# A change to a kernel

A Trainium2 kernel in raw Bass. Each change is traced through the code before it is run; then its result is given, and at the end why.

## The inputs

From the reference program:

~~~python
kernel_name = 'mk_xattn_seq_d4_seqx_r4_43d468'
~~~

The reference program's inputs, by name, type and shape:

~~~text
x: float32 [32, 112, 256]
ctx_1024: float32 [32, 375, 256]
L0_xattn_wq: float32 [1024, 256]
L0_xattn_wk: float32 [256, 256]
L0_xattn_wv: float32 [256, 256]
L0_xattn_wo: float32 [256, 1024]
L0_xattn_gq: float32 [256]
L0_xattn_gkv: float32 [256]
L1_xattn_ln1_g: float32 [256]
L1_xattn_ln1_b: float32 [256]
L1_xattn_ln2_g: float32 [256]
L1_xattn_ln2_b: float32 [256]
L1_xattn_ln3_g: float32 [256]
L1_xattn_ln3_b: float32 [256]
L1_xattn_a1_wq: float32 [256, 256]
L1_xattn_a1_wk: float32 [256, 256]
L1_xattn_a1_wv: float32 [256, 256]
L1_xattn_a1_wo: float32 [256, 256]
L1_xattn_a1_bo: float32 [256]
L1_xattn_a2_wq: float32 [256, 256]
L1_xattn_a2_wk: float32 [256, 256]
L1_xattn_a2_wv: float32 [256, 256]
L1_xattn_a2_wo: float32 [256, 256]
L1_xattn_a2_bo: float32 [256]
L1_xattn_ff_w1: float32 [256, 2048]
L1_xattn_ff_b1: float32 [2048]
L1_xattn_ff_w2: float32 [1024, 256]
L1_xattn_ff_b2: float32 [256]
L1_xattn_d_q1: float32 [1]
L1_xattn_d_k1: float32 [1]
L1_xattn_d_v1: float32 [1]
L1_xattn_d_w1: float32 [1]
L1_xattn_d_q2: float32 [1]
L1_xattn_d_k2: float32 [1]
L1_xattn_d_v2: float32 [1]
L1_xattn_d_w2: float32 [1]
L2_xattn_ln1_w: float32 [256]
L2_xattn_ln1_b: float32 [256]
L2_xattn_ln2_w: float32 [256]
L2_xattn_ln2_b: float32 [256]
L2_xattn_Wq: float32 [16, 64, 256]
L2_xattn_Wk: float32 [16, 64, 256]
L2_xattn_Wv: float32 [16, 64, 256]
L2_xattn_Wproj: float32 [256, 1024]
L2_xattn_bproj: float32 [256]
L2_xattn_W1: float32 [1024, 256]
L2_xattn_b1: float32 [1024]
L2_xattn_W2: float32 [256, 1024]
L2_xattn_b2: float32 [256]
L3_xattn_mq_w: float32 [16, 256, 16]
L3_xattn_mq_b: float32 [16, 16]
L3_xattn_mk_w: float32 [16, 256, 16]
L3_xattn_mk_b: float32 [16, 16]
L3_xattn_mv_w: float32 [16, 256, 16]
L3_xattn_mv_b: float32 [16, 16]
L3_xattn_m_proj_w: float32 [256, 256]
L3_xattn_m_proj_b: float32 [256]
L3_xattn_cq_w: float32 [16, 256, 16]
L3_xattn_cq_b: float32 [16, 16]
L3_xattn_ck_w: float32 [16, 256, 16]
L3_xattn_ck_b: float32 [16, 16]
L3_xattn_cv_w: float32 [16, 256, 16]
L3_xattn_cv_b: float32 [16, 16]
L3_xattn_c_proj_w: float32 [256, 256]
L3_xattn_c_proj_b: float32 [256]
L3_xattn_f_w1: float32 [256, 1024]
L3_xattn_f_b1: float32 [1024]
L3_xattn_f_w2: float32 [1024, 256]
L3_xattn_f_b2: float32 [256]
L3_xattn_ln1_g: float32 [256]
L3_xattn_ln1_b: float32 [256]
L3_xattn_ln2_g: float32 [256]
L3_xattn_ln2_b: float32 [256]
L3_xattn_ln3_g: float32 [256]
L3_xattn_ln3_b: float32 [256]
~~~

## The kernel

This version passes the check below. Parts that the changes do not touch are left out, as marked.

~~~python
from contextlib import ExitStack
from dataclasses import dataclass
import numpy as np
import concourse.bass as bass
from concourse import mybir
ALU = mybir.AluOpType
ACT = mybir.ActivationFunctionType
AX = mybir.AxisListType.X
F32 = mybir.dt.float32
BF16 = mybir.dt.bfloat16
U16 = mybir.dt.uint16
P = 128
B, S, T, D = 32, 112, 375, 256
PER = 2
STREAMS = B // PER
N = PER * S
KC = D // P
H = 16
EPS = 1e-5
ROUND = 12582912.0
HIDE = -1e30
CHUNKS = 3
# ... lines 23 to 31 stand in the diff
XS = 5
HS = 3
# ... lines 34 to 40 stand in the diff
WEIGHTS = [
    {"q": (KC, 1024), "k": (KC, 256), "v": (KC, 256), "o": (8, 256)},
    {"q": (KC, 256), "k": (KC, 256), "v": (KC, 256), "o": (KC, 256),
     "q2": (KC, 256), "k2": (KC, 256), "v2": (KC, 256), "o2": (KC, 256),
     "f1": (KC, 2048), "f2": (8, 256)},
    {"q": (KC, 1024), "k": (KC, 1024), "v": (KC, 1024), "o": (8, 256), "f1": (KC, 1024), "f2": (8, 256)},
    {"q": (KC, 256), "k": (KC, 256), "v": (KC, 256), "o": (KC, 256),
     "q2": (KC, 256), "k2": (KC, 256), "v2": (KC, 256), "o2": (KC, 256),
# ... lines 49 to 88 left out
QUANTISED = ("q", "q2", "k", "k2", "ck", "v", "cv")
# ... lines 90 to 109 left out
class Job:
# ... lines 111 to 115 left out
    by: str
    of: object = None
    index: int = -1
    nth: int = 0
# ... lines 120 to 127 stand in the diff
    layer: int
    s: int
    n: int
def mm(n, count):
    return count * n / 600.0
class Step:
    def __init__(self, kind, x, by, cost, pos):
        self.kind, self.x, self.by, self.cost, self.pos = kind, x, by, cost, pos
        self.then, self.left, self.end = [], 0, None
class Plan:
    def __init__(self):
        self.octets, self.pairs, self.units, self.jobs, self.norms = [], [], [], [], []
        self.at, self.steps = {}, {}
        self.place_attention()
        for layer in range(4):
# ... lines 143 to 146 left out
        for step in list(self.steps.values()):
# ... lines 148 to 152 left out
    def octet(self, layer, attn, s, b, half):
# ... lines 154 to 156 left out
    def pair(self, o):
        k = 2 * len(o.pairs)
        us = tuple(Unit(len(self.units) + i, o, k + i) for i in range(2))
        self.units += us
        self.pairs.append(Pair(len(self.pairs), o, us))
        o.pairs += (self.pairs[-1],)
    def place_attention(self):
        for layer in range(4):
            for s in range(STREAMS):
                cross = [(layer, "cross", s, b, half) for b in (2 * s, 2 * s + 1) for half in range(2)]
# ... lines 167 to 170 left out
                    own = [(layer, "self", s + 1, b, 0) for b in (2 * s + 2, 2 * s + 3)] if s < STREAMS - 1 else []
                    places = (0, 1)
                for i, o in enumerate(cross):
                    o = self.octet(*o)
# ... lines 175 to 188 stand in the diff
            for i, u in enumerate(p.units):
                if o.layer != 1 and not self.in_words(o):
                    self.turn_of[u] = self.job(p.index + lag + 0.1 * i, "turn", o.layer, o.s, o.b, 0, "VA", u)
# ... lines 192 to 207 stand in the diff
        return [o for o in self.octets if (o.layer, o.attn, o.s) == (layer, attn, s)]
    def span(self, layer, attn, s):
        os = self.octets_of(layer, attn, s)
        return os[0].pairs[0].index, os[-1].pairs[-1].index + 1
    def first(self, layer, b, half):
        return [o for o in self.octets if (o.layer, o.attn, o.b, o.half) == (layer, "cross", b, half)][0].pairs[0].index
    def job(self, pos, kind, layer, s, b, m, by, of=None):
        j = Job(kind, layer, s, b, m, by, of)
        j.pos = pos
# ... lines 217 to 219 left out
    def row(self, start, end, items):
        for i, (kind, layer, s, b, m, by) in enumerate(items):
            self.job(start + (end - start) * i / max(1, len(items) - 1), kind, layer, s, b, m, by)
# ... lines 223 to 228 left out
    def context(self, layer, b):
# ... lines 230 to 240 left out
        else:
            by = "A" if layer == 1 else "VA"
            self.row(c - (4.5 if layer == 3 and b == 0 else 7.5), c - 1.0, [("ck", layer, s, b, m, by) for m in range(2)]
                     + [("cv", layer, s, b, m, by) for m in range(2)])
    def wide(self, layer, s):
        c, e = self.span(layer, "cross", s)
        early = 3 if layer == 0 else 0
        self.norm(c - 13.5, c - 12.3 + early, layer, s, 0)
# ... lines 249 to 255 stand in the diff
            self.row(e + 15.5, e + 17.0, [("f2", layer, s, 0, m, "V") for m in range(KC)])
    def narrow(self, layer, s):
        a, z = self.span(layer, "self", s)
        by = "A" if layer == 1 else "VA"
        self.norm(a - 12.5, a - 11.3, layer, s, 0)
        late = 5.5 if layer == 3 and s == 0 else 0
        self.row(a - 9.5 + late, a - 2.3 + late / 5.5, [(kind, layer, s, 0, m, by) for kind in "kq" for m in range(KC)]
# ... lines 263 to 278 left out
    def number(self):
# ... lines 280 to 286 left out
        rounded = sorted((j for j in self.jobs if j.layer == 1 and j.kind in QUANTISED), key=lambda j: j.pos)
        for i, j in enumerate(rounded):
            j.place = i
        self.rounded = rounded
# ... lines 291 to 305 left out
        if j.kind in ("mean", "var"):
# ... lines 307 to 315 left out
        if j.kind in ("o", "f2", "o2"):
# ... lines 317 to 334 left out
    def clip_cost(self, j):
        return {"q": 0.75, "q2": 0.75, "k": 0.4, "ck": 0.4, "v": 0.5}.get(j.kind, 1.1 if j.m == 0 else 0.55)
    def add(self, kind, x, by, cost, pos):
        self.steps[kind, x] = Step(kind, x, by, cost, pos)
    def list_steps(self):
        for p in self.pairs:
            own, q = p.octet.attn == "self", p.octet.layer == 1
            o_ = p.octet
            scores = (0.3 if not own else 0.45) if q else (0.83 if not own else 1.2)
            if self.lead(p) is p:
                self.add("scores", p, "T", scores * (1.1 if o_.layer in (1, 3) and o_.layer in QUADS else 2 if o_.layer in QUADS else 1), p.index)
            self.add("max", p, "V", 1.12 if own else 0.96, p.index + 0.3)
            self.add("exp", p, "A", (3.5 if own else 1.32) + (0.32 if q else 0), p.index + 0.5)
            self.add("invert", p, "V", 0.17, p.index + 0.9)
# ... lines 349 to 357 stand in the diff
        for j in self.jobs:
            self.add("job", j, "T", self.tensor_cost(j), j.pos)
# ... lines 360 to 366 stand in the diff
                self.add("fold", n, "G", 0.5, self.mean_of[n].pos - 0.4)
            self.add("square", n, "A", 0.58, j.pos - 0.8)
            if n.layer != 1:
                self.add("foldsq", n, "G", 0.5, j.pos - 0.4)
            self.add("scale", n, "V", 0.95, j.pos + 0.4)
            if n.layer:
                self.add("bias", n, "A", 0.95, j.pos + 0.6)
# ... lines 374 to 381 left out
        for layer in range(4):
# ... lines 383 to 408 left out
        for layer in (1, 3):
# ... lines 410 to 416 left out
    def before(self, kind, x):
# ... lines 418 to 428 left out
        elif kind == "exp":
            yield "max", x
            if x.index >= ES // 2:
                if self.pairs[x.index - ES // 2].octet.layer == 1:
                    yield "eight", self.pairs[x.index - ES // 2]
                elif self.in_words(self.pairs[x.index - ES // 2].octet):
                    yield "split", self.pairs[x.index - ES // 2]
                else:
                    for u in self.pairs[x.index - ES // 2].units:
# ... lines 438 to 444 stand in the diff
            for p in self.halves_before(x):
                yield "flip", p
        elif kind == "merge":
            yield "flip", x
            for o in self.probs_before(x.octet):
                yield "job", self.pv_of[o]
        elif kind == "flip" and self.in_words(x.octet):
# ... lines 452 to 533 left out
        layer = j.layer
# ... lines 535 to 561 left out
        elif j.kind in ("ck", "cv"):
# ... lines 563 to 602 left out
        layer, s = j.layer, j.s
# ... lines 604 to 609 left out
        elif j.kind in ("q", "q2"):
# ... lines 611 to 633 left out
        elif j.kind in ("f1", "up"):
# ... lines 635 to 663 left out
    def keys_user(self, layer, b, half=0):
        return {0: b, 1: 32 + b, 2: 64 + 2 * b + half, 3: 128 + b}[layer]
# ... lines 666 to 676 left out
    def keys_users(self, user):
        found = self.keys_octets(user - KS) if user >= KS else []
        if 64 <= user < 64 + KS:
            for s in range(13, 16):
                found = found + self.octets_of(1, "self", s)
        return found
    def own_keys_users(self, layer, s):
        found = self.octets_of(layer, "self", s - KS) if s >= KS else []
        if layer == 3 and 1 <= s <= KS:
            for user in range(124, 128):
                if user % KS == (s + 1) % KS or s == KS:
                    found = found + self.keys_octets(user)
        return found
    def query_users(self, layer, attn, s):
        if layer in (0, 2):
            if s >= 2:
                return self.octets_of(layer, "cross", s - 2)
            return self.octets_of(1, "cross", 14 + s) if layer == 2 else []
        if attn == "cross":
            return self.octets_of(layer, "cross", s - 2) if s >= 2 else self.octets_of(layer - 1, "cross", 14 + s)
        if layer == 1:
            return self.octets_of(1, "self", s - KS) if s >= KS else []
        return self.octets_of(3, "self", s - 2) if s >= 2 else []
# ... lines 700 to 704 left out
        if o.layer in (1, 3):
# ... lines 706 to 722 left out
    def arrange(self):
        engines = ("T", "V", "A", "G", "D")
        waiting = {e: [] for e in (*engines, "VA")}
        place = lambda step: step.pos
        self.order = {e: [] for e in engines}
        self.ring, self.nth = [], {}
        self.by, self.split_by = {}, {}
        free = {e: 0.0 for e in engines}
        counts, events, serial = {}, [], 0
# ... lines 732 to 734 left out
        for s in self.steps.values():
            if not s.left:
                waiting[s.by].append(s)
        now, left = 0.0, len(self.steps)
        while left:
            for e in engines:
                if free[e] > now:
                    continue
                step = None
                if e == "T":
# ... lines 745 to 747 left out
                    open_ = [w for w in waiting["T"] if w.pos <= undone[behind].pos + AHEAD
                             and not (full and w.kind == "job")]
                else:
                    open_ = waiting[e] + (waiting["VA"] if e in "VA" else [])
                if open_:
                    step = min(open_, key=place)
                    waiting[step.by].remove(step)
                if step is None:
                    continue
                left -= 1
                cost = step.cost
                step.end = now + cost
                free[e] = now + (0.3 if e == "D" else cost)
# ... lines 761 to 768 stand in the diff
                    self.split_by[step.x] = e
                if step.kind == "job":
                    step.x.index = len(self.ring)
                    self.ring.append(step.x)
                elif step.kind == "save":
                    step.x.by, step.x.nth = e, counts[e, "save"]
                events += [(free[e], serial, None), (step.end + 0.1, serial + 1, step)]
# ... lines 776 to 780 left out
            now, _, step = event
# ... lines 782 to 785 left out
            for s in step.then:
                s.left -= 1
                if not s.left:
                    waiting[s.by].append(s)
def four_layers(nc, x_in, ctx_in, w_in, v_in, c_in, causal_in, out):
    plan = Plan()
    with ExitStack() as stack:
        def sb(name, shape, dt=F32):
            return stack.enter_context(nc.sbuf_tensor(name, shape, dt))
        def sem(name):
            return stack.enter_context(nc.semaphore(name))
# ... lines 797 to 804 left out
        qmask = sb("qmask", [P, 8])
# ... lines 806 to 809 left out
        squares = sb("squares", [P, 2, KC, N])
        rdev = sb("rdev", [P, 2, N])
        ctx = sb("ctx", [P, 2, KC, T])
        q = sb("q", [P, 2, 8 * N])
        keys = sb("keys", [P, KS, 4 * T])
        values = sb("values", [P, VS, CHUNKS * 512])
        own = sb("own", [P, 2, PER * 512])
# ... lines 817 to 824 stand in the diff
        nmax = sb("nmax", [P, ES, 4])
        nmaxc = sb("nmaxc", [P, ES, 4])
        sums = sb("sums", [P, ES, 4])
        rsum = sb("rsum", [P, ES, 4])
        rsumw = sb("rsumw", [P, ES, 4])
# ... lines 830 to 842 left out
        rounded = part(work[:, :], 8 * N, [4, 512])
# ... lines 844 to 847 left out
        x_loaded = [sem(f"x_loaded_{i}") for i in range(XS)]
        x_stored = [sem(f"x_stored_{i}") for i in range(XS)]
        ctx_loaded = [sem(f"ctx_loaded_{i}") for i in range(2)]
        weights_loaded = [sem(f"weights_loaded_{i}") for i in range(len(PARTS))]
        vectors_loaded = sem("vectors_loaded")
        consts_loaded = sem("consts_loaded")
        causal_loaded = sem("causal_loaded")
        consts_made = sem("consts_made")
        setup_done = sem("setup_done")
        setup_chain = sem("setup_chain")
        job_done = sem("job_done")
        saved = {"V": sem("saved_v"), "A": sem("saved_a")}
        squared = sem("squared")
        folded = sem("folded")
        squares_folded = sem("squares_folded")
        ctx_folded = sem("ctx_folded")
        logged = sem("logged")
        scaled = sem("scaled")
        biased = sem("biased")
# ... lines 867 to 874 stand in the diff
        maxed = sem("maxed")
        expd = sem("expd")
        inverted = sem("inverted")
        weighed = sem("weighed")
        stepped = sem("stepped")
        halved = {"V": sem("halved_v"), "G": sem("halved_g")}
        merged = {"V": sem("merged_v"), "A": sem("merged_a")}
        turned = [sem(f"turned_{i}") for i in range(FLIPS)]
        zeroed = sem("zeroed")
        shifted = sem("shifted")
        ranked = sem("ranked")
# ... lines 886 to 891 left out
        def vec(layer, name, m=0):
            a = sum(VCOLS[:layer]) + columns(VECTORS[layer], name)[0] + m
            return vectors[:, a:a + 1]
        def const(name, rows=P):
# ... lines 896 to 908 left out
        def masked_queries(layer, attn, s):
            dt = BF16 if layer == 1 else F32
            if attn == "cross":
                return part(q[:, s % 2, :], 0, [KC, 2, N], dt)
            if layer == 1:
                return part(keys[:, (s + 1) % KS, :], 974, [KC, 2, N], dt)
            return part(work[:, :], 8 * N + (s % 2) * 896, [KC, 2, N], dt)
        def own_keys(layer, s):
            dt = BF16 if layer == 1 else F32
            if layer == 3 and s == 0:
                return part(work[:, :], 8 * N + 1792, [KC, N], dt)
            return part(keys[:, (s + 1) % KS, :], 750, [KC, N], dt)
        def cross_keys(layer, b, half=0):
            slot = plan.keys_user(layer, b, half) % KS
            if layer == 2:
                return part(keys[:, slot, :], 0, [4, T])
            return part(keys[:, slot, :], 0, [KC, T], BF16 if layer == 1 else F32)
        def cross_values(layer, b, half=0):
# ... lines 927 to 945 left out
        def score_operands(u, n):
            o = u.octet
            t = tokens(o.b)
            if o.layer in (0, 2):
                rows, tile = slice(64 * (u.k % 2), 64 * (u.k % 2) + 64), u.k // 2
                k = cross_keys(0, o.b)[rows, o.half, :] if o.layer == 0 else cross_keys(2, o.b, o.half)[rows, tile, :]
                return query_tile(o.layer, o.s, 4 * o.half + tile)[rows, t], k
            rows = slice(32 * (u.k % 4), 32 * (u.k % 4) + 32)
# ... lines 954 to 962 left out
        def pair_slots(p):
            return slice(slot(p.units[0]), slot(p.units[0]) + 2)
        def e_of(u):
# ... lines 966 to 974 stand in the diff
            o = p.octet
            at = p.units[0].k * CHUNKS
            return part(probs[:, o.index % 2, :], 0, [8 * CHUNKS, S])[:, at:at + 2 * CHUNKS, :]
        def split(eng, wait, p):
            wait.wait_ge(weighed, nth["weigh", p])
            for before in plan.halves_before(p):
                flip_done(wait, before)
# ... lines 982 to 984 left out
        def merge(wait, p):
            flip_done(wait, p)
            wait.done([plan.pv_of[o] for o in plan.probs_before(p.octet)])
            to = merged_of(p).rearrange("p a n -> p (a n)").bitcast(U16).rearrange("p (m h) -> p m h", h=2)
            return to, planes_of(p).rearrange("p (h m) -> p m h", h=2)
        def flipped(p):
            o, runs = p.octet, 4 if is_own(p.octet) else CHUNKS
            at = p.units[0].k * runs
            return part(probs[:, o.index % 2, :], 0, [8 * runs, S], BF16)[:, at:at + 2 * runs, :]
# ... lines 994 to 1021 left out
        def quantised_shape(j):
            if j.kind in ("q", "q2", "k"):
                return P, N
            if j.kind == "ck":
                return P, T
            if j.kind == "v":
                return S, D
            return (P, 2 * D) if j.m == 0 else (T - 2 * P, D)
# ... lines 1030 to 1033 left out
        def value_parts(j, src):
            if j.layer == 0:
                to = cross_values(0, j.b)
                if j.m == 0:
                    rows = chunk_rows(0, 0)
                    return [(to[rows, 0:2, :], src[rows, :].rearrange("p (c n) -> p c n", c=2))]
                rows = chunk_rows(0, 2)
                return [(to[rows, 2, :], src[rows, 0:D])]
            if j.layer == 2:
                rows = chunk_rows(2, j.m % 3)
                return [(cross_values(2, j.b, j.m // 3)[rows, j.m % 3, :], src[rows, :])]
            if j.kind == "v":
                places = [(own_values(j.layer, j.b)[0:S, :], src[0:S, 0:D])]
            else:
                to = cross_values(j.layer, j.b)
                rows = [chunk_rows(j.layer, c) for c in range(CHUNKS)]
                places = ([(to[rows[c], c, :], src[rows[c], c * D:(c + 1) * D]) for c in range(2)] if j.m == 0
                          else [(to[rows[2], 2, :], src[rows[2], 0:D])])
            found = []
            for d, s_ in places:
                d = d.rearrange("p (a e n) -> p a e n", a=8, e=2)
                s_ = s_.rearrange("p (a e n) -> p a e n", a=8, e=2)
                for odd in range(2):
                    found.append((d[:, :, odd, 16 * odd:16 * odd + 16], s_[:, :, odd, :]))
            return found
        class Waits:
            def __init__(self, eng):
                self.eng, self.met = eng, {}
            def wait_ge(self, semaphore, value):
                if value > self.met.get(semaphore.num, 0):
                    self.met[semaphore.num] = value
                    self.eng.wait_ge(semaphore, value)
            def saves(self, jobs):
# ... lines 1067 to 1074 stand in the diff
                else:
                    self.saves(jobs)
            def done(self, jobs):
                self.wait_ge(job_done, max([j.index for j in jobs], default=-1) + 1)
        every, nth = plan.every, plan.nth
        eight_bit = {}
        for kind, by in (("exp", "A"), ("weigh", "G")):
# ... lines 1082 to 1085 left out
        def normed(wait, n):
            if n.layer == 0:
                wait.wait_ge(scaled, nth["scale", n])
            else:
                wait.wait_ge(biased, nth["bias", n])
# ... lines 1091 to 1093 left out
        def scores_done(wait, octets):
            wait.wait_ge(scored, max([nth["scores", plan.lead(o.pairs[-1])] for o in octets], default=0))
# ... lines 1096 to 1121 left out
            wait.wait_ge(weights_loaded[part_of(layer, name)], 16)
        def flip_done(wait, p):
            n = nth["flip", p] - 1
            wait.wait_ge(turned[n % FLIPS], 16 * (n // FLIPS + 1))
# ... lines 1126 to 1132 stand in the diff
                    continue
                j = x_
                if j.index >= RING:
                    wait.saves([plan.ring[j.index - RING]])
# ... lines 1137 to 1144 left out
        def tensor_scores(pe, wait, p):
# ... lines 1146 to 1150 left out
            if p.index >= 2:
                wait.wait_ge(expd, max(nth["exp", plan.pairs[p.index - 1 - i]] for i in range(2)
# ... lines 1153 to 1157 left out
            nt, width = count_of(o), width_of(o)
# ... lines 1159 to 1168 left out
        def tensor_turn(pe, wait, j, ps):
# ... lines 1170 to 1172 left out
            dst, idt, src = ps[:, :], ident, e_of(u)
# ... lines 1174 to 1180 left out
        def tensor_heads(pe, wait, j, ps):
# ... lines 1182 to 1186 left out
            elif plan.in_words(o):
                for p in o.pairs:
                    wait.wait_ge(merged[plan.by[p]], nth["merge", p])
            else:
                wait.saves([plan.turn_of[u] for p in o.pairs for u in p.units])
# ... lines 1192 to 1227 left out
        def tensor_product(pe, wait, j, ps):
# ... lines 1229 to 1284 left out
            normed(wait, n)
            if j.kind == "v":
                return product(ps[0:S, 0:D], ((h_of(n)[:, k, tokens(j.b)], wt[:, k, :]) for k in range(KC)))
            return product(ps[:, 0:N], ((wt[:, k, j.m * P:(j.m + 1) * P], h_of(n)[:, k, :]) for k in range(KC)))
# ... lines 1289 to 1295 stand in the diff
            for kind, x_ in plan.order["A"]:
                if kind == "square":
                    n = x_
# ... lines 1299 to 1312 left out
                elif kind == "bias":
                    n = x_
                    name = "b" if n.n == 0 else f"b{n.n + 1}"
                    wait.wait_ge(scaled, nth["scale", n])
                    for k in range(KC):
                        ins = nc.scalar.activation(h_of(n)[:, k, :], h_of(n)[:, k, :], ACT.Identity,
                                                   bias=vec(n.layer, name, k))
# ... lines 1320 to 1323 left out
                    act.preload_act_table_set(TABLES)
                elif kind == "exp":
                    scalar_exp(wait, x_)
# ... lines 1327 to 1334 stand in the diff
            o = p.octet
            wait.wait_ge(maxed, nth["max", p])
            if p.index >= ES // 2:
                before = plan.pairs[p.index - ES // 2]
                if before.octet.layer == 1:
                    wait.wait_ge(stepped, nth["eight", before])
                elif plan.in_words(before.octet):
                    wait.wait_ge(halved[plan.split_by[before]], nth["split", before])
                else:
                    wait.done([plan.turn_of[u] for u in before.units])
            a = 0 if is_own(o) else 8
            width = width_of(o)
            if o.layer == 1:
                nc.scalar.activation(nmaxc[0:S, pair_slots(p), 0:count_of(o)], nmax[0:S, pair_slots(p), 0:count_of(o)],
                                     ACT.Identity, scale=quant[0:S, a + 4:a + 5]).then_inc(shifted, 1)
                wait.wait_ge(shifted, eight_bit_nth(p, "exp"))
            for u in p.units:
                for n in range(count_of(o)):
                    minus = (nmaxc if o.layer == 1 else nmax)[0:S, slot(u), n:n + 1]
                    ins = nc.scalar.activation(e_of(u)[:, n * width:(n + 1) * width],
                                               score_bank(u)[0:S, n * width:(n + 1) * width], ACT.Exp,
                                               bias=minus,
# ... lines 1357 to 1387 stand in the diff
            wait.done([j])
            if j.kind == "turn":
                dst, src = take_parts(j)
                take_free(wait, j)
                ins = nc.scalar.copy(dst, src)
            elif j.kind == "var":
                n = j.norm
                if n.index >= 2:
                    wait.wait_ge(scaled, nth["scale", plan.norms[n.index - 2]])
                to = rdev[:, n.index % 2, :]
                nc.scalar.activation(to, ps[:, 0:N], ACT.Ln, bias=eps[:, :]).then_inc(logged, 1)
# ... lines 1399 to 1401 left out
            elif j.kind == "cvar":
                if j.b:
                    wait.wait_ge(ctx_scaled, nth["cscale", j.b - 1])
                nc.scalar.activation(ctx_rdev, ps[:, 0:T], ACT.Ln, bias=eps[:, :]).then_inc(logged, 1)
# ... lines 1406 to 1408 left out
            elif layer == 1 and j.kind in QUANTISED:
                if j.place >= 4:
                    wait.clips([plan.rounded[j.place - 4]])
                rows, width = quantised_shape(j)
                ins = nc.scalar.activation(rounded[0:rows, j.place % 4, 0:width], ps[0:rows, 0:width], ACT.Identity,
                                           bias=magic[0:rows, :], scale=factor(j)[0:rows, :])
            elif j.kind == "pv":
# ... lines 1416 to 1420 left out
                ins = nc.scalar.activation(heads[:, at:at + n_, tokens(o.b)],
                                           ps[:, 0:n_ * S].rearrange("p (i n) -> p i n", i=n_), ACT.Identity,
                                           scale=quant[:, a + 7:a + 8])
# ... lines 1424 to 1426 left out
            elif j.kind in ("q", "q2") and layer == 3:
                attn = "cross" if j.kind == "q2" else "self"
                a = 4 + (2 if j.kind == "q2" else 0)
                scores_done(wait, plan.query_users(3, attn, j.s))
                to = masked_queries(3, attn, j.s)
                for odd in range(2):
                    at = 2 * (a - 4 + odd) + j.m
                    ins = nc.scalar.activation(to[:, j.m, odd, :], ps[:, 0:N], ACT.Identity,
                                               scale=qmask[:, a + odd:a + odd + 1], bias=qbias[:, at:at + 1])
            elif j.kind == "q":
                scores_done(wait, plan.query_users(layer, "cross", j.s))
# ... lines 1438 to 1441 left out
            elif j.kind == "k":
                scores_done(wait, plan.own_keys_users(3, j.s))
                ins = nc.scalar.activation(own_keys(3, j.s)[:, j.m, :], ps[:, 0:N], ACT.Identity,
                                           bias=vec(3, "kb", j.m))
            elif j.kind == "ck":
                half, m = (j.m // 4, j.m % 4) if layer == 2 else (0, j.m)
                scores_done(wait, plan.keys_users(plan.keys_user(layer, j.b, half)))
                dst = cross_keys(layer, j.b, half)[:, m, :]
# ... lines 1450 to 1453 left out
            elif j.kind in ("v", "cv"):
                values_ready(wait, j)
# ... lines 1456 to 1459 left out
            ins.then_inc(saved["A"], 1)
            return logs
        def values_ready(wait, j):
            if j.kind == "v":
                own_values_free(wait, j.layer, j.s)
            else:
                values_free(wait, j.layer, plan.keys_user(j.layer, j.b, j.m // 3 if j.layer == 2 else 0))
# ... lines 1467 to 1470 left out
        def vector_program(dve):
            wait = Waits(dve)
            vector_setup(dve, wait)
            for kind, x_ in plan.order["V"]:
                if kind == "max":
                    p, o = x_, x_.octet
                    nt, width = count_of(o), width_of(o)
# ... lines 1478 to 1502 left out
                elif kind == "cscale":
                    wait.saves(every(0, "cvar", b=x_))
                    ctx_loads(wait, 0, x_)
                    if x_:
                        wait.done(every(0, "ck", "cv", b=x_ - 1))
# ... lines 1508 to 1511 left out
                elif kind == "split":
                    for to, src in split(dve, wait, x_):
                        ins = dve.tensor_copy(to, src)
                    ins.then_inc(halved["V"], 1)
                elif kind == "merge":
                    to, src = merge(wait, x_)
                    dve.tensor_copy(to, src).then_inc(merged["V"], 1)
# ... lines 1519 to 1525 stand in the diff
                        src = e[0:S, pair_slots(p), :].rearrange("p a (i n) -> p (a i) n", n=S)
                    else:
# ... lines 1528 to 1561 stand in the diff
            wait.done([j])
            if j.kind == "turn":
                dst, src = take_parts(j)
                take_free(wait, j)
                ins = dve.tensor_copy(dst, src)
# ... lines 1567 to 1571 left out
            elif j.kind == "pv":
# ... lines 1573 to 1577 left out
                dst = heads[:, at:at + n_, tokens(o.b)]
# ... lines 1579 to 1595 left out
            elif j.kind in ("q", "q2") and layer == 3:
                attn = "cross" if j.kind == "q2" else "self"
                a = 4 + (2 if j.kind == "q2" else 0)
                scores_done(wait, plan.query_users(3, attn, j.s))
# ... lines 1600 to 1603 left out
            elif j.kind == "q":
                scores_done(wait, plan.query_users(layer, "cross", j.s))
# ... lines 1606 to 1617 left out
            elif j.kind == "k":
                scores_done(wait, plan.own_keys_users(3, j.s))
                ins = dve.tensor_scalar(own_keys(3, j.s)[:, j.m, :], ps[:, 0:N], vec(3, "kb", j.m), None, ALU.add)
            elif j.kind == "ck":
                half, m = (j.m // 4, j.m % 4) if layer == 2 else (0, j.m)
                scores_done(wait, plan.keys_users(plan.keys_user(layer, j.b, half)))
                dst = cross_keys(layer, j.b, half)[:, m, :]
# ... lines 1625 to 1628 left out
            elif j.kind in ("v", "cv"):
                values_ready(wait, j)
# ... lines 1631 to 1634 left out
            ins.then_inc(saved["V"], 1)
        def vector_setup(dve, wait):
            wait.wait_ge(consts_loaded, 16)
            dve.tensor_copy(ident_b[:, :], ident).then_inc(consts_made, 1)
            wait.wait_ge(causal_loaded, 16)
# ... lines 1640 to 1646 stand in the diff
                ins.then_inc(setup_chain, 1)
                dve.wait_ge(setup_chain, count[0])
            for a in range(2):
                n = "2" if a else ""
                o = 8 * a
                dq, dk, dv, dw = (vec(1, d + n) for d in ("dq", "dk", "dv", "dw"))
                for i, d in enumerate((dq, dk, dv, dw)):
# ... lines 1654 to 1661 left out
                for odd, name in enumerate(("even", "odd")):
                    mask = qmask[:, 2 * a + odd:2 * a + odd + 1]
                    after(dve.tensor_scalar(mask, const(name), sign, None, ALU.mult))
                    after(dve.tensor_scalar(qshift[:, 2 * a + odd:2 * a + odd + 1], mask, -ROUND, None, ALU.mult))
            for a in range(2):
                for odd, name in enumerate(("even", "odd")):
                    i = 2 * a + odd
                    mask = qmask[:, 4 + i:5 + i]
                    after(dve.tensor_scalar(mask, const(name), 0.25, None, ALU.mult))
                    for m in range(KC):
# ... lines 1672 to 1686 stand in the diff
                    x_loads(wait, n.layer, n.s)
                    wait.saves(plan.residual(plan.mean_of[n]))
                    if n.index >= 2:
                        wait.done([plan.var_of[plan.norms[n.index - 2]]])
                    to = squares[:, n.index % 2, 0, :]
                    nc.gpsimd.tensor_tensor(to, x_of(n)[:, 0, :], x_of(n)[:, 1, :], ALU.add).then_inc(folded, 1)
                    continue
# ... lines 1694 to 1698 left out
                if kind == "cfold":
# ... lines 1700 to 1702 left out
                    continue
                if kind == "zero":
                    if x_ == "own":
                        wait.done(plan.own_values_end())
                        nc.gpsimd.memset(own[:, :, :], 0.0).then_inc(zeroed, 1)
                        continue
                    layer, at = x_
# ... lines 1710 to 1715 stand in the diff
                    r = rounded[0:rows, x_.place % 4, 0:width]
                    wait.saves([x_])
                    nc.gpsimd.tensor_scalar(r, r, ROUND + 127.0, ROUND - 128.0, ALU.min, ALU.max).then_inc(clamped, 1)
                    continue
                if kind == "split":
                    for to, src in split(pool, wait, x_):
                        ins = nc.gpsimd.tensor_scalar(to, src, 1.0, 0.0, ALU.mult, ALU.add)
                    ins.then_inc(halved["G"], 1)
# ... lines 1724 to 1726 left out
                width = width_of(o)
                if o.layer == 1:
                    a = 0 if is_own(o) else 8
                    nc.gpsimd.tensor_scalar(rsumw[0:S, pair_slots(p), 0:count_of(o)], rsum[0:S, pair_slots(p), 0:count_of(o)],
                                            quant[0:S, a + 3:a + 4], 0.0, ALU.mult, ALU.add).then_inc(ranked, 1)
# ... lines 1732 to 1742 left out
        def sync_program(sp):
            wait = Waits(sp)
            sp.dma_start(consts[:, :], c_in).then_inc(consts_loaded, 16)
            for layer in range(4):
                a = sum(VCOLS[:layer])
                sp.dma_start(vectors[:, a:a + VCOLS[layer]], v_in[layer]).then_inc(vectors_loaded, 16)
            sp.dma_start(squares_f[:, 0:4 * S], causal_in).then_inc(causal_loaded, 16)
            for kind, x_ in plan.order["D"]:
                if kind == "x":
# ... lines 1752 to 1755 left out
                    if layer:
                        before = stream(layer - 1, s)
                        wait.wait_ge(x_stored[before % XS], 16 * (before // XS + 1))
                    src = x_in if layer == 0 else out
                    sp.dma_start(x[:, g % XS, :, :], src[s]).then_inc(x_loaded[g % XS], 16)
                elif kind == "flip":
                    p = x_
                    n = nth["flip", p] - 1
                    if plan.in_words(p.octet):
                        wait.wait_ge(halved[plan.split_by[p]], nth["split", p])
                        i = plan.nth_halved[p]
                        if i >= PLANES:
                            before = plan.halved[i - PLANES]
                            wait.wait_ge(merged[plan.by[before]], nth["merge", before])
                        sp.dma_start(planes_of(p).rearrange("p (a n) -> p a n", n=S), halves_of(p),
                                     transpose=True).then_inc(turned[n % FLIPS], 16)
                        continue
                    wait.wait_ge(stepped, nth["eight", p])
                    wait.done([plan.pv_of[o] for o in plan.probs_before(p.octet)])
                    sp.dma_start(flipped(p), steps_of(p), transpose=True).then_inc(turned[n % FLIPS], 16)
                elif kind == "store":
                    layer, s = x_
                    g = stream(layer, s)
                    wait.saves(every(layer, "f2" if layer else "o", s=s))
                    sp.dma_start(out[s], x[:, g % XS, :, :]).then_inc(x_stored[g % XS], 16)
                elif kind == "ctx":
                    layer, b = x_
                    c = 32 * layer + b
                    if c >= 2:
# ... lines 1785 to 1787 left out
                        else:
                            wait.done(every(l2, "ck", "cv", b=b2))
                    sp.dma_start(ctx[:, b % 2, :, :], ctx_in[b]).then_inc(ctx_loaded[b % 2], 16)
                else:
# ... lines 1792 to 1794 left out
                    sp.dma_start(weights[:, at:at + z - a], w_in[layer][:, a:z]).then_inc(weights_loaded[x_], 16)
# ... lines 1796 to 1818 left out
def kernel(**inputs):
# ... lines 1820 to 1848 left out
    row = np.arange(P)
# ... lines 1850 to 1868 left out
~~~

## The check

Each version is built for the chip and then run in the instruction-level simulator with its race detector on. The run must end, and the outputs must be finite and agree with the reference within bounds. A version can fail by a data race, a semaphore race, a deadlock, NaN or inf, wrong values, a read of memory that it has not written, or a refusal by the build. The simulator fills memory that was never written with NaN and refuses most reads of bytes that still belong to an earlier tile.

## Change 1, to the kernel above

~~~diff
--- before.py
+++ after.py
@@ -23,9 +23,9 @@
 R = T // CHUNKS
 ES = 8
 FLIPS = 8
-STEPSLOTS = 4
-WORDS = (2, )
+WORDS = (0, 2)
 SPLIT_BY = ("G",)
+MERGE_BY = "V"
 SPLITS = 3
 PLANES = 2
 RING = 4
@@ -34,7 +34,7 @@
 KS = 3
 VS = 4
 TURN_LAG = 2.2
-QUADS = (0, 2, 3)
+QUADS = (2, 3)
 PV_BY = ("V", "VA", "V", "V")
 AHEAD = 6.0
 TABLES = "natural_log_exp_and_others"
@@ -120,8 +120,6 @@
     pos: float = 0.0
     norm: object = None
     place: int = 0
-    clip_by: str = ""
-    clip_nth: int = 0
 @dataclass(eq=False)
 class Norm:
     index: int
@@ -175,14 +173,17 @@
                     beside = self.octet(*own[places.index(i)]) if own and i in places else None
                     for n in range(4):
                         self.pair(o)
-                        if beside and n == 1:
+                        if beside and layer in (1, 0) and layer == 1:
+                            if n in (1, 2):
+                                self.pair(beside)
+                        elif beside and n == 1:
                             self.pair(beside)
                             self.pair(beside)
         self.turn_of, self.pv_of = {}, {}
         self.halved = [p for p in self.pairs if self.in_words(p.octet)]
         self.nth_halved = {p: i for i, p in enumerate(self.halved)}
-        self.ones = [p for p in self.pairs if p.octet.layer == 1]
-        self.nth_of_one = {p: i for i, p in enumerate(self.ones)}
+        self.turned = [p for p in self.pairs if p.octet.layer == 1 or self.in_words(p.octet)]
+        self.nth_turned = {p: i for i, p in enumerate(self.turned)}
         for p in self.pairs:
             o = p.octet
             lag = TURN_LAG
@@ -192,16 +193,8 @@
             if p is o.pairs[-1] and len(o.pairs) == (2 if o.attn == "self" else 4):
                 self.pv_of[o] = self.job(p.index + (3.4 if o.layer == 1 else (4.5, 0, 3.9, 4.3)[o.layer] if self.in_words(o) else lag + 0.5), "pv", o.layer, o.s, o.b, o.half, PV_BY[o.layer], o)
     def halves_before(self, p):
-        i = self.nth_halved[p]
-        found = [self.halved[i - SPLITS]] if i >= SPLITS else []
-        if p in [h for h in self.halved if h.octet.layer > 1][:SPLITS]:
-            found = found + self.ones[-STEPSLOTS:]
-        return found
-    def steps_before(self, p):
-        i = self.nth_of_one[p]
-        if i >= STEPSLOTS:
-            return [self.ones[i - STEPSLOTS]]
-        return [h for h in self.halved if h.octet.layer == 0][-SPLITS:]
+        i = self.nth_turned[p]
+        return [self.turned[i - SPLITS]] if i >= SPLITS else []
     def in_words(self, o):
         return o.layer in WORDS and o.attn == "cross"
     def octets_of(self, layer, attn, s):
@@ -249,7 +242,8 @@
         self.row(c - 10.7 + early, c - 1.3, [("q", layer, s, 0, m, "VA") for m in range(8)])
         for b in (2 * s, 2 * s + 1):
             self.context(layer, b)
-        self.row(e + 3.5, e + 4.6, [("o", layer, s, 0, m, "V") for m in range(KC)])
+        late = 1.0 if layer == 0 else 0
+        self.row(e + 3.5 + late, e + 4.6 + late, [("o", layer, s, 0, m, "V") for m in range(KC)])
         if layer == 2:
             self.norm(e + 6.2, e + 7.3, layer, s, 1)
             self.row(e + 8.7, e + 14.0, [("f1", layer, s, 0, m, "VA") for m in range(8)])
@@ -349,9 +343,9 @@
             self.add("weigh", p, "G", (2.7 if own else 1.15) + (0.3 if q else 0), p.index + 1.0)
             if self.in_words(o_):
                 by = SPLIT_BY[self.nth_halved[p] % len(SPLIT_BY)]
-                self.add("split", p, by, 1.7, p.index + 1.4)
-                self.add("flip", p, "D", 4.2, p.index + 1.6)
-                self.add("merge", p, "VA", 1.45, p.index + 2.4)
+                self.add("split", p, by, 1.7 if by == "G" else 1.1, p.index + 1.4)
+                self.add("flip", p, "D", 3.5, p.index + 1.6)
+                self.add("merge", p, MERGE_BY, 0.9 if MERGE_BY == "V" else 1.2, p.index + 2.4)
             if q:
                 self.add("eight", p, "V", 1.0 if own else 0.85, p.index + 1.6)
                 self.add("flip", p, "D", 2.5, p.index + 1.8)
@@ -360,7 +354,7 @@
             self.add("save", j, j.by, self.save_cost(j), j.pos + 0.2)
             if j.layer == 1 and j.kind in QUANTISED:
                 self.add("clamp", j, "G", 0.55 if j.kind in ("ck", "cv") else 0.4, j.pos + 0.3)
-                self.add("clip", j, "VA", self.clip_cost(j), j.pos + 0.5)
+                self.add("clip", j, "G", self.clip_cost(j), j.pos + 0.4)
         for n in self.norms:
             j = self.var_of[n]
             if n.layer > 1:
@@ -438,7 +432,7 @@
                         yield "job", self.turn_of[u]
         elif kind == "eight":
             yield "weigh", x
-            for p in self.steps_before(x):
+            for p in self.halves_before(x):
                 yield "flip", p
         elif kind == "split":
             yield "weigh", x
@@ -761,8 +755,6 @@
                 self.order[e].append((step.kind, step.x))
                 counts[e, step.kind] = counts.get((e, step.kind), 0) + 1
                 self.nth[step.kind, step.x] = counts[e, step.kind]
-                if step.kind == "clip":
-                    step.x.clip_by, step.x.clip_nth = e, counts[e, "clip"]
                 if step.kind == "merge":
                     self.by[step.x] = e
                 if step.kind == "split":
@@ -817,8 +809,6 @@
         probs = sb("probs", [P, 2, CHUNKS * 8 * S])
         e = sb("e", [P, ES, 4 * S])
         halves = sb("halves", [P, SPLITS, 4 * CHUNKS * P], U16)
-        steps = halves[:, :, :].rearrange("p a n -> p (a n)")[:, 0:STEPSLOTS * 8 * P].bitcast(BF16).rearrange(
-            "p (a n) -> p a n", a=STEPSLOTS)
         planes = sb("planes", [P, PLANES, 4 * CHUNKS * S], U16)
         heads = sb("heads", [P, 16, N])
         work = sb("work", [P, 8 * N + 2240])
@@ -867,8 +857,7 @@
         ctx_squared = sem("ctx_squared")
         ctx_scaled = sem("ctx_scaled")
         clamped = sem("clamped")
-        clipped = {"V": sem("clipped_v"), "A": sem("clipped_a")}
-        minus_magic = sb("minus_magic", [P, 1])
+        clipped = sem("clipped")
         qshift = sb("qshift", [P, 4])
         gated = sem("gated")
         scored = sem("scored")
@@ -966,9 +955,9 @@
             return e[0:S, slot(u), :]
         def steps_of(p):
             runs = 4 if is_own(p.octet) else CHUNKS
-            return steps[0:S, plan.nth_of_one[p] % STEPSLOTS, 0:2 * runs * P]
+            return halves[0:S, plan.nth_turned[p] % SPLITS, 0:2 * runs * P].bitcast(BF16)
         def halves_of(p):
-            return halves[0:S, plan.nth_halved[p] % SPLITS, :]
+            return halves[0:S, plan.nth_turned[p] % SPLITS, :]
         def planes_of(p):
             return planes[:, plan.nth_halved[p] % PLANES, :]
         def merged_of(p):
@@ -1067,8 +1056,7 @@
                 for by in "VA":
                     self.wait_ge(saved[by], max([j.nth for j in jobs if j.by == by], default=0))
             def clips(self, jobs):
-                for by in "VA":
-                    self.wait_ge(clipped[by], max([j.clip_nth for j in jobs if j.clip_by == by], default=0))
+                self.wait_ge(clipped, max([nth["clip", j] for j in jobs], default=0))
             def products(self, jobs):
                 if jobs[0].layer == 1 and jobs[0].kind in QUANTISED:
                     self.clips(jobs)
@@ -1126,7 +1114,7 @@
         def tensor_program(pe):
             wait = Waits(pe)
             wait.wait_ge(consts_loaded, 16)
-            wait.wait_ge(consts_made, 8)
+            wait.wait_ge(consts_made, 7)
             for kind, x_ in plan.order["T"]:
                 if kind == "scores":
                     tensor_scores(pe, wait, x_)
@@ -1289,7 +1277,7 @@
         def scalar_program(act):
             wait = Waits(act)
             act.preload_act_table_set(TABLES)
-            wait.wait_ge(consts_made, 8)
+            wait.wait_ge(consts_made, 7)
             wait.wait_ge(vectors_loaded, 16 * 4)
             wait.wait_ge(setup_done, 1)
             logs = 0
@@ -1327,8 +1315,6 @@
                 elif kind == "merge":
                     to, src = merge(wait, x_)
                     nc.scalar.copy(to, src).then_inc(merged["A"], 1)
-                elif kind == "clip":
-                    scalar_clip(wait, x_)
                 else:
                     logs = scalar_save(act, wait, x_, logs)
         def scalar_exp(wait, p):
@@ -1357,31 +1343,6 @@
                                                scale=quant[0:S, a + 4:a + 5] if o.layer == 1 else 1.0,
                                                accum_out=sums[0:S, slot(u), n:n + 1])
             ins.then_inc(expd, 1)
-        def scalar_clip(wait, j):
-            wait.wait_ge(clamped, nth["clamp", j])
-            rows, width = quantised_shape(j)
-            c = j.place % 4
-            r = rounded[0:rows, c, 0:width]
-            shift = minus_magic[0:rows, :]
-            if j.kind in ("q", "q2"):
-                attn = "cross" if j.kind == "q2" else "self"
-                a = 2 if j.kind == "q2" else 0
-                scores_done(wait, plan.query_users(1, attn, j.s))
-                to = masked_queries(1, attn, j.s)
-                for odd in range(2):
-                    ins = nc.scalar.activation(to[:, j.m, odd, :], r, ACT.Identity, bias=qshift[:, a + odd:a + odd + 1],
-                                               scale=qmask[:, a + odd:a + odd + 1])
-            elif j.kind == "k":
-                scores_done(wait, plan.own_keys_users(1, j.s))
-                ins = nc.scalar.activation(own_keys(1, j.s)[:, j.m, :], r, ACT.Identity, bias=shift)
-            elif j.kind == "ck":
-                scores_done(wait, plan.keys_users(plan.keys_user(1, j.b)))
-                ins = nc.scalar.activation(cross_keys(1, j.b)[:, j.m, :], r, ACT.Identity, bias=shift)
-            else:
-                values_ready(wait, j)
-                for dst, src in value_parts(j, rounded[:, c, :]):
-                    ins = nc.scalar.activation(dst, src, ACT.Identity, bias=shift)
-            ins.then_inc(clipped["A"], 1)
         def scalar_save(act, wait, j, logs):
             layer = j.layer
             ps = ring[j.index % RING]
@@ -1519,7 +1480,7 @@
                 elif kind == "eight":
                     p = x_
                     wait.wait_ge(weighed, nth["weigh", p])
-                    for before in plan.steps_before(p):
+                    for before in plan.halves_before(p):
                         flip_done(wait, before)
                     if is_own(p.octet):
                         to = steps_of(p).rearrange("p (i n) -> p i n", n=P)[:, :, 0:S]
@@ -1528,34 +1489,8 @@
                         to = steps_of(p).rearrange("p (a n) -> p a n", a=2)[:, :, 0:T]
                         src = e[0:S, pair_slots(p), 0:T]
                     dve.tensor_scalar(to, src, ROUND + 255.0, ROUND, ALU.min, ALU.subtract).then_inc(stepped, 1)
-                elif kind == "clip":
-                    vector_clip(dve, wait, x_)
                 else:
                     vector_save(dve, wait, x_)
-        def vector_clip(dve, wait, j):
-            wait.wait_ge(clamped, nth["clamp", j])
-            rows, width = quantised_shape(j)
-            c = j.place % 4
-            r = rounded[0:rows, c, 0:width]
-            if j.kind in ("q", "q2"):
-                attn = "cross" if j.kind == "q2" else "self"
-                a = 2 if j.kind == "q2" else 0
-                scores_done(wait, plan.query_users(1, attn, j.s))
-                to = masked_queries(1, attn, j.s)
-                for odd in range(2):
-                    ins = dve.tensor_scalar(to[:, j.m, odd, :], r, ROUND, qmask[:, a + odd:a + odd + 1],
-                                            ALU.subtract, ALU.mult)
-            elif j.kind == "k":
-                scores_done(wait, plan.own_keys_users(1, j.s))
-                ins = dve.tensor_scalar(own_keys(1, j.s)[:, j.m, :], r, ROUND, None, ALU.subtract)
-            elif j.kind == "ck":
-                scores_done(wait, plan.keys_users(plan.keys_user(1, j.b)))
-                ins = dve.tensor_scalar(cross_keys(1, j.b)[:, j.m, :], r, ROUND, None, ALU.subtract)
-            else:
-                values_ready(wait, j)
-                for dst, src in value_parts(j, rounded[:, c, :]):
-                    ins = dve.tensor_scalar(dst, src, ROUND, None, ALU.subtract)
-            ins.then_inc(clipped["V"], 1)
         def vector_save(dve, wait, j):
             layer = j.layer
             ps = ring[j.index % RING]
@@ -1640,7 +1575,7 @@
             dve.tensor_copy(causal_b[:, :, :], squares_f[:, 0:4 * S].rearrange("p (a n) -> p a n", a=4)).then_inc(
                 consts_made, 1)
             wait.wait_ge(vectors_loaded, 16 * 4)
-            wait.wait_ge(consts_made, 8)
+            wait.wait_ge(consts_made, 7)
             count = [0]
             def after(ins):
                 count[0] += 1
@@ -1672,15 +1607,40 @@
                         after(dve.tensor_scalar(qbias[:, 2 * i + m:2 * i + m + 1], vec(3, "q2b" if a else "qb", m), mask,
                                                 None, ALU.mult))
             dve.sem_inc(setup_done, 1)
+        def pool_clip(wait, j):
+            wait.wait_ge(clamped, nth["clamp", j])
+            rows, width = quantised_shape(j)
+            r = rounded[0:rows, j.place % 4, 0:width]
+            if j.kind in ("q", "q2"):
+                attn = "cross" if j.kind == "q2" else "self"
+                a = 2 if j.kind == "q2" else 0
+                scores_done(wait, plan.query_users(1, attn, j.s))
+                to = masked_queries(1, attn, j.s)
+                for odd in range(2):
+                    ins = nc.gpsimd.tensor_scalar(to[:, j.m, odd, :], r, qmask[:, a + odd:a + odd + 1],
+                                                  qshift[:, a + odd:a + odd + 1], ALU.mult, ALU.add)
+            elif j.kind in ("k", "ck"):
+                if j.kind == "k":
+                    scores_done(wait, plan.own_keys_users(1, j.s))
+                    to = own_keys(1, j.s)[:, j.m, :]
+                else:
+                    scores_done(wait, plan.keys_users(plan.keys_user(1, j.b)))
+                    to = cross_keys(1, j.b)[:, j.m, :]
+                ins = nc.gpsimd.tensor_scalar(to, r, 1.0, -ROUND, ALU.mult, ALU.add)
+            else:
+                values_ready(wait, j)
+                for dst, src in value_parts(j, rounded[:, j.place % 4, :]):
+                    ins = nc.gpsimd.tensor_scalar(dst, src, 1.0, -ROUND, ALU.mult, ALU.add)
+            ins.then_inc(clipped, 1)
         def pool_program(pool):
             wait = Waits(pool)
             nc.gpsimd.memset(mean_w[:, :], 1.0 / D).then_inc(consts_made, 1)
             nc.gpsimd.memset(eps[:, :], EPS).then_inc(consts_made, 1)
             nc.gpsimd.memset(magic[:, :], ROUND).then_inc(consts_made, 1)
-            nc.gpsimd.memset(minus_magic[:, :], -ROUND).then_inc(consts_made, 1)
             nc.gpsimd.memset(halves[:, :, :], 0).then_inc(consts_made, 1)
             nc.gpsimd.memset(own[:, :, :], 0.0).then_inc(zeroed, 1)
             nc.gpsimd.memset(ctx_rdev, 0.0).then_inc(consts_made, 1)
+            wait.wait_ge(setup_done, 1)
             for kind, x_ in plan.order["G"]:
                 if kind == "fold":
                     n = x_
@@ -1710,6 +1670,9 @@
                     wait.done(plan.value_users((32 if layer == 1 else 128) + at - VS))
                     words = 768 if layer == 1 else 1536
                     nc.gpsimd.memset(values[:, at, 0:words], 0.0).then_inc(zeroed, 1)
+                    continue
+                if kind == "clip":
+                    pool_clip(wait, x_)
                     continue
                 if kind == "clamp":
                     rows, width = quantised_shape(x_)
~~~

### Trace

1. The diff, hunk by hunk.
 - Constants: `STEPSLOTS` goes, `WORDS` gains layer 0, `MERGE_BY = "V"` is new, `QUADS` loses layer 0.
 - `Job` loses `clip_by` and `clip_nth`.
 - In the layer 1 loop, own pairs now follow cross pairs 1 and 2 instead of both following pair 1.
 - `ones` becomes `turned`; `halves_before` uses one index; `steps_before` goes.
 - Layer 0 "o" moves 1.0 later.
 - Flip and merge costs change; merge goes to V and clip to G.
 - "eight" depends on `halves_before`; `arrange` stops recording clip fields.
 - The `steps` view and `minus_magic` go; `clipped` becomes one semaphore.
 - `steps_of` and `halves_of` share `nth_turned % SPLITS`; `clips` waits on `clipped`.
 - `consts_made` thresholds go from 8 to 7.
 - `scalar_clip` and `vector_clip` go; `pool_clip` comes, with a `setup_done` wait on Pool.

2. Can `consts_made` reach 7? DVE contributes `ident_b` and `causal_b`, which is 2. Pool contributes `mean_w`, `eps`, `magic`, `halves` and `ctx_rdev`, which is 5. The `own` memset increments `zeroed` instead. The sum is 7, the new threshold in all three waiters.

3. Does the new `wait.wait_ge(setup_done, 1)` on Pool close a cycle? DVE reaches `dve.sem_inc(setup_done, 1)` after `consts_made` 7, and Pool issues its five increments before its own wait. The other DVE waits are on loads from SP and on DVE's own `setup_chain`. No cycle forms. This wait also orders the Pool memset of `halves` before the first Pool split: Pool instructions are not a barrier between its cores, as the Trainium skill says, but DVE has seen count 7 before it signals.

4. Is `qmask` ready for Pool? Each `after(...)` increments `setup_chain` and DVE waits for it before the next op, so `qmask` and `qshift` have landed when `setup_done` rises.

5. Arithmetic of `pool_clip`. The old DVE form was (r − ROUND) × mask; the new one is r × mask + qshift with `qshift` = −ROUND × mask. `mask` is `const(name)` times `sign`. The line defining `sign` is left out; the removed ACT form used the same two columns, and r × ±1 is exact in fp32. For k and values, r × 1.0 − ROUND is an exact small integer. Operands lie in SBUF (`rounded`, `keys`, `values`, `own`, `q`), so the PSUM ban on Pool is respected. `[P, 1]` scalars on `nc.gpsimd.tensor_scalar` also occur in the `rsumw` line.

6. Waits that left with the removed clips: `clamped`, `scores_done` for q, k and ck, and `values_ready`. All reappear in `pool_clip`, including the `clamped` wait between the Pool clamp and the Pool clip. Reuse of `rounded`: place 4 waits on `wait.clips([plan.rounded[0]])`. Every clip is now on G, so `nth["clip", j]` counts one engine's increments on one semaphore, and threshold n is met only by the nth clip. That settles the semaphore.

7. Slots of `halves`. Shape is [128, 3, 1536] U16. Words use 1536 columns; layer 1 own uses 2·4·128 = 1024 and cross 768, so all fit in a row. First trips: turned 0, 1, 2 take slots 0, 1, 2 without a wait. Turned 3 takes slot 0 and waits for the flip of turned 0. In the middle, where layer 0 gives way to layer 1, turned i still waits for turned i − 3, whatever its layer. The same holds from layer 1 to layer 2, and for the last pair. Both `split` and the "eight" branch run `flip_done` over that list, so a writer never overtakes the DMA read.

8. Can two flips share a `turned` semaphore in flight? Eight semaphores serve at most three outstanding slots, since a slot's writer waits for the earlier flip. Flip n + 8 therefore cannot fill the count for flip n unless the D order strays far from pair order.

9. `planes` and `probs` for layer 0. Flip i waits for the merge of i − 2 (`PLANES` = 2) on `merged[plan.by[before]]`, now always V. The merge waits for its flip and for pv of `probs_before`. `tensor_heads` waits on `merged` for `in_words` octets. No turn job is made for layer 0, and `scalar_exp` chooses the `halved` wait for it, so no missing `turn_of` key is looked up on printed lines.

10. Could layer 0 leave bytes that hurt layer 1? The fp32 half-words of layer 0 stay in columns that "eight" skips: own columns 112 to 127 of each 128. Read as BF16, such bits may be NaN, where earlier layer 1 ran before any words. The flip carries them to `probs` rows beyond S. They matter only if pv contracts over those rows. Values are stored at `[0:S]` and `chunk_rows`; the pv matmul and `chunk_rows` are left out. This stays open without a printed line that shows a read.

11. Does the layer 0 chunk layout match? Words must place chunks as `cross_values(0, ...)` stores them. The three lines of `split` and `chunk_rows` are left out. The printed `value_parts` goes through `chunk_rows(0, ...)` and `chunk_rows(2, ...)` alike, and the layer 0 entry 4.5 in the pv position tuple was already there for words. Nothing printed contradicts the layout.

12. `QUADS` without layer 0: each pair is its own lead, as in layer 1. `score_operands` for layer 0 uses rows 64·(k % 2), tile k // 2, independent of quads. The bank waits are partly left out; pairs wait for earlier `expd` counts.

13. Layer 1 pair order becomes c0, c1, own0, c2, own1, c3. The own octet still has two pairs, so `pv_of` is made, and cross and own have adjacent octet indices, hence different `probs` slots. `arrange` rebuilds every queue from dependencies, so the moved positions, the later "o" and the heavier Pool load change order rather than waits.

14. Weighing. No certain fault appears. The riskiest new access is sharing `halves` between words and steps across layers, closed by `return [self.turned[i - SPLITS]] if i >= SPLITS else []` with both writers waiting on it. The residual risk is NaN from stale padding, or a layer 0 layout mismatch on unseen lines. The forecast is that the version should pass.

Verdict before the run: it passes the check (chance of passing: 73 in 100).

### Result

The version produced NaN or inf.

~~~text
NonfiniteError: halves has 32 nan elements, 0.027901785714285712%
~~~

## Trying a fix

Step 10 found this: 32 of 114,688 elements is the NaN share of 112 rows by 1,024 columns, an own pair's `steps_of` read by its flip. Layer 0's low half-words lie in the skipped padding. It has to be zeroed after the earlier flip, before `stepped` rises.

~~~diff
--- before.py
+++ after.py
@@ -1483,4 +1483,8 @@
                     for before in plan.halves_before(p):
                         flip_done(wait, before)
+                        if plan.in_words(before.octet):
+                            run, used = (P, S) if is_own(p.octet) else (CHUNKS * P, T)
+                            pads = steps_of(p).rearrange("p (i n) -> p i n", n=run)[:, :, used:run]
+                            dve.memset(pads, 0.0)
                     if is_own(p.octet):
                         to = steps_of(p).rearrange("p (i n) -> p i n", n=P)[:, :, 0:S]
~~~

Each layer 1 user that follows words in its slot now clears its own padding after the words' flip and before the instruction that raises `stepped`. Own clearing covers the cross padding; after a cross user, own padding holds finite steps, zeros or high half-words. The memset and the step write are disjoint. The risks are the view accepted by `memset`, a layout on left-out lines and a later fault that the NaN hid; passing is likelier than not. Chance of passing: 74 in 100.

The patched version passed the check.

The pass confirms that stale padding was the source of the NaN and that no later fault hid behind it; the patched version was not run on a chip. The patch cures the fault: seven pairs zero the padding that they are about to send. It adds only seven DVE memsets. The forecast's high half-words after a cross user rest partly on the left-out lines of `split`. Clearing the whole slot there would also serve, with a semaphore between the clear and the step write.

## Why change 1 failed

The message names `halves`, and its percentage fits the view of 112 rows by 1,024 columns that the flip of an own pair reads. The rule is inferred from that: in this checker the source of a floating-point DMA must be finite wherever the DMA reads it, used later or not. Before the change, zeros from the `halves` memset and finite steps filled these columns. The Trainium skill describes the DMA transpose as reordering 2-byte data, so a chip would likely not mind this read; whether pv reads those rows is in left-out lines. If it does not, the outputs were right without the patch, and the memsets only satisfy the checker.

The trace in hindsight. Step 10 had the right bytes and the right columns and then dismissed them: "They matter only if pv contracts over those rows." It assumed, without checking, that only a consumer of the transposed data counts. The DMA is itself a reader of BF16 data, and `steps_of` returns the padded 1024 or 768 columns, as printed. The check also lists "NaN or inf" among the failures without limiting it to the outputs. Step 14 then ranked this as residual risk and called slot sharing closed by `halves_before`, which orders accesses but does not clean padding.

Step 11's possible layout mismatch is not borne out by the patched version's result.

To carry over. When a change lets raw 16-bit words occupy a buffer that is later viewed as BF16, compare the columns written with the columns the DMA reads: in this checker stale padding that decodes as NaN or inf fails at the DMA source, whether or not anything uses it afterwards.
